# A change to a kernel

A Trainium2 kernel in raw Bass. Each change is traced through the code before it is run; then its result is given, and at the end why.

## The inputs

From the reference program:

~~~python
kernel_name = 'mk_conv_seq_d4_conv_nchw16_2bd185'
~~~

The reference program's inputs, by name, type and shape:

~~~text
x: float32 [8, 16, 512, 512]
L0_conv_w1: float32 [16, 16, 3, 3]
L0_conv_b1: float32 [16]
L0_conv_w2: float32 [16, 16, 3, 3]
L0_conv_b2: float32 [16]
L1_conv_W: float32 [16, 16, 3, 3]
L1_conv_b: float32 [16]
L2_conv_alpha_param: float32 []
L2_conv_beta_param: float32 []
L3_conv_weight: float32 [16, 16, 3, 3]
L3_conv_gamma: float32 [16]
L3_conv_beta: float32 [16]
~~~

## The kernel

This version passes the check below. Parts that the changes do not touch are left out, as marked.

~~~python
import numpy as np
import concourse.bass as bass
from concourse import mybir
from contextlib import ExitStack, contextmanager
F32 = mybir.dt.float32
F32R = mybir.dt.float32r
I32 = mybir.dt.int32
ACT = mybir.ActivationFunctionType
ALU = mybir.AluOpType
AX = mybir.AxisListType
SIDE = 512
P = 128
STEPS = 10
IMAGES = 4
STACK = IMAGES * SIDE
VALID = P - 4
BLOCKS = -(-(STACK - 4) // VALID)
ITEMS = (BLOCKS + 1) // 2
INNER = SIDE - 2
# ... lines 20 to 32 left out
def surface_constants():
# ... lines 34 to 39 left out
    for t, block in enumerate(sets):
        for p in range(P):
            row = VALID * block + p
            if (p < 2 and block > 0) or p >= P - 2 or row >= STACK:
                continue
            inner = min(max(row % SIDE, 1), SIDE - 2)
            for m, kernel in enumerate(kernels):
                half = len(kernel) // 2
                for tap in range(-half, half + 1):
                    if 0 <= inner + tap < SIDE:
                        source = row - row % SIDE + inner + tap - VALID * block
                        mats[source, t, m, p] = kernel[tap + half]
    masks = np.zeros((P, 4), np.float32)
    masks[2:P - 2, 0], masks[2:P - 2, 1] = 0.7, 0.3
    masks[0:P - 2, 2], masks[0:P - 2, 3] = 0.7, 0.3
# ... lines 55 to 66 stand in the diff
        masks = sb("masks", [P, 4])
        coef = sb("coef", [P, 6])
        cst = sb("cst", [P, 4])
        u = sb("u", [P, BLOCKS, SIDE])
        xst = sb("xst", [P, 4, SIDE])
        ost = sb("ost", [P, 4, SIDE])
        hi = sb("hi", [P, 5, SIDE + 2], F32R)
        lo = sb("lo", [P, 5, SIDE + 2], F32R)
        T = {}
        for name in ("px", "ga", "gb", "rs", "cs", "g", "w", "rt", "x1", "x2", "x3", "kd", "hd"):
            T[name] = sb("t_" + name, [P, 2 if clip or name in SINGLE else 5 if name in OWN_LAST else 4, INNER])
# ... lines 78 to 81 left out
        psum = ctx.enter_context(nc.psum_tensor(tag + "psum", [P, 8, 512], F32))
# ... lines 83 to 87 left out
        S = {n: sem(n) for n in names}
        seam = [sem(f"seam{k}") for k in range(ITEMS)]
        edge = {b // 2: sem(f"edge{b}") for b in EDGE_BLOCKS}
        x_in = [sem("x_in_even"), sem("x_in_odd")]
        stored = [sem(f"stored{i}") for i in range(4)]
# ... lines 93 to 95 left out
        def place(size, k):
            first = 4 if size == 5 and k == ITEMS - 1 else 2 * (k % 2) if size > 2 else 0
# ... lines 98 to 108 left out
        def ps(q, k):
            at = banks(q, k)
# ... lines 111 to 123 left out
        block = ctx.enter_context(nc.Block())
# ... lines 125 to 127 left out
        def _(sp):
# ... lines 129 to 135 left out
            def load(g, k):
                for b in range(2 * k, 2 * k + nb(k)):
                    rows = min(P, STACK - VALID * b)
# ... lines 139 to 221 left out
        def _(act):
# ... lines 223 to 234 left out
            def step(n0, t, g, first, final):
                def ux_copy(k, n):
                    act.wait_ge(S["mm_ux"], n + 1)
                    act.wait_ge(S["w"], old("px", n, k, first))
                    nc.scalar.activation(tile("px", k), ps("ux", k), ACT.Copy).then_inc(S["px"], 1)
                def next_hi(k, n):
                    nxt = (k + 1) % ITEMS
                    split_hi(n + 1, t + (nxt == 0), nxt, first and nxt > 0)
                def uy_square(k, n):
                    act.wait_ge(S["qc" if clip else "mm_uy"], n + 1)
                    act.wait_ge(S["x1"], old("gb", n, k, first))
                    act.wait_ge(S["g"], old("gb", n, k, first))
                    nc.scalar.activation(tile("gb", k), tile("qc", k) if clip else ps("uy", k), ACT.Square).then_inc(S["gb"], 1)
                def ux_square(k, n):
                    act.wait_ge(S["px"], n + 1)
                    act.wait_ge(S["x2"], old("ga", n, k, first))
                    act.wait_ge(S["g"], old("ga", n, k, first))
                    nc.scalar.activation(tile("ga", k), tile("px", k), ACT.Square).then_inc(S["ga"], 1)
                def uxx_copy(k, n):
                    act.wait_ge(S["mm_uxx"], n + 1)
                    act.wait_ge(S["rt"], old("rs", n, k, first))
                    nc.scalar.activation(tile("rs", k), ps("uxx", k), ACT.Copy).then_inc(S["rs"], 1)
                def uxy_square(k, n):
                    act.wait_ge(S["sc" if clip else "mm_uxy"], n + 1)
                    act.wait_ge(S["num1"], old("cs", n, k, first))
                    nc.scalar.activation(tile("cs", k), tile("sc", k) if clip else ps("uxy", k), ACT.Square).then_inc(S["cs"], 1)
                def gauss_square(k, n):
                    act.wait_ge(S["g"], n + 1)
                    act.wait_ge(S["k0"], old("kd", n, k, first))
                    nc.scalar.activation(tile("kd", k), tile("g", k), ACT.Square, bias=cst[:, 0:1]).then_inc(S["kd1"], 1)
                def gauss_log(k, n):
                    act.wait_ge(S["kd1"], n + 1)
                    nc.scalar.activation(tile("kd", k), tile("kd", k), ACT.Ln, bias=cst[:, 2:3]).then_inc(S["kd2"], 1)
                def gauss_exp(k, n):
                    act.wait_ge(S["kd2"], n + 1)
                    nc.scalar.activation(tile("kd", k), tile("kd", k), ACT.Exp, scale=-1.0).then_inc(S["rk"], 1)
                def mean_log(k, n):
                    act.wait_ge(S["g"], n + 1)
                    act.wait_ge(S["h0"], old("hd", n, k, first))
                    nc.scalar.activation(tile("hd", k), tile("g", k), ACT.Ln, bias=cst[:, 1:2]).then_inc(S["hd1"], 1)
                def mean_exp(k, n):
                    act.wait_ge(S["hd1"], n + 1)
                    nc.scalar.activation(tile("hd", k), tile("hd", k), ACT.Exp, scale=1.5, bias=cst[:, 3:4]).then_inc(S["hd2"], 1)
                def mean_log2(k, n):
                    act.wait_ge(S["hd2"], n + 1)
                    nc.scalar.activation(tile("hd", k), tile("hd", k), ACT.Ln, bias=cst[:, 2:3]).then_inc(S["hd3"], 1)
                def mean_exp2(k, n):
                    act.wait_ge(S["hd3"], n + 1)
                    nc.scalar.activation(tile("hd", k), tile("hd", k), ACT.Exp, scale=-1.0).then_inc(S["rh"], 1)
                def scaled_input(k, n):
                    for j in range(nb(k)):
                        m = 2 if 2 * k + j == 0 else 0
                        s = xst[:, 2 * (k % 2) + j, :]
                        act.wait_ge(x_in[k % 2], 16 * (g * slot_uses(k % 2 * 2) + g * slot_uses(k % 2 * 2 + 1) + k - k % 2 + nb(k)))
# ... lines 289 to 309 stand in the diff
            pe.wait_ge(S["mats_r"], n_sets)
            def free(q, k, n):
                if k == 0:
                    who = {"ux": [("ux", 1), ("uy", 1)], "uy": [("uyy", 1)], "uxx": [("uxy", 1)],
                           "uyy": [("uxx", 1), ("uyy", 1)], "uxy": [("ux", 0)]}[q]
                elif k == ITEMS - 1:
                    who = {"ux": [("uxy", 2)], "uy": [("uxy", 2)], "uxx": [("uxx", 1)], "uyy": [("uxx", 1)],
                           "uxy": [("uyy", 1)]}[q]
                elif k % 2 == 0:
# ... lines 319 to 328 left out
            with pe.Fori(0, groups * STEPS) as t:
                n0 = pe.snap(t * ITEMS)
                for k in range(ITEMS):
                    n = n0 + k
                    for q in ORDER:
# ... lines 334 to 337 left out
                        for j in range(nb(k)):
# ... lines 339 to 341 left out
                            for i, (part, shift, m) in enumerate(todo):
                                last = nc.tensor.matmul(psum[:, banks(q, k) + j, 0:INNER], mats[:, mset, m, :],
# ... lines 344 to 347 left out
        def _(pool):
            pool.wait_ge(S["coefs"], 4)
            def step(n0, t, g, first, final):
# ... lines 351 to 365 left out
        def _(dve):
# ... lines 367 to 393 left out
            def step(n0, t, g, first, final):
# ... lines 395 to 401 left out
                def next_lo(k, n):
                    nxt = (k + 1) % ITEMS
                    split_lo(n + 1, t + (nxt == 0), nxt)
                def term_uxx(k, n):
                    dve.wait_ge(S["rs"], n + 1)
                    dve.wait_ge(S["x"], old("x1", n, k, first))
                    V.scalar_tensor_tensor(out=tile("x1", k), in0=tile("gb", k), scalar=1.0, in1=tile("rs", k) if clip else ps("uxx", k),
                                           op0=ALU.add, op1=ALU.mult).then_inc(S["x1"], 1)
                def terms_uyy(k, n):
# ... lines 411 to 418 left out
                def term_uxy(k, n):
# ... lines 420 to 425 left out
                def mean_sum(k, n):
                    dve.wait_ge(S["x12"], n + 1)
                    dve.wait_ge(S["x3"], n + 1)
                    V.tensor_tensor(out=tile("x3", k), in0=tile("x3", k), in1=tile("x1", k), op=ALU.add).then_inc(S["x"], 1)
                def gauss(k, n):
                    dve.wait_ge(S["num1"], n + 1)
                    dve.wait_ge(S["rk"], n + 1)
                    V.tensor_tensor(out=tile("rt", k), in0=tile("rt", k), in1=tile("kd", k), op=ALU.mult).then_inc(S["k0"], 1)
                def gauss_clip(k, n):
                    dve.wait_ge(S["k0"], n + 1)
                    V.tensor_scalar(tile("rt", k), tile("rt", k), 5.0, -5.0, ALU.min, ALU.max).then_inc(S["k1"], 1)
                def mean(k, n):
                    dve.wait_ge(S["x"], n + 1)
                    dve.wait_ge(S["rh"], n + 1)
                    V.scalar_tensor_tensor(out=tile("x3", k), in0=tile("x3", k), scalar=coef[:, 3:4], in1=tile("hd", k),
                                           op0=ALU.mult, op1=ALU.mult).then_inc(S["h0"], 1)
                def mean_clip(k, n):
                    dve.wait_ge(S["h0"], n + 1)
                    V.tensor_scalar(tile("x3", k), tile("x3", k), coef[:, 4:5], coef[:, 5:6], ALU.min, ALU.max).then_inc(S["h1"], 1)
                def both(k, n):
                    dve.wait_ge(S["h1"], n + 1)
                    dve.wait_ge(S["k1"], n + 1)
                    V.scalar_tensor_tensor(out=tile("x3", k), in0=tile("rt", k), scalar=coef[:, 2:3], in1=tile("x3", k),
                                           op0=ALU.mult, op1=ALU.add).then_inc(S["d"], 1)
                def both_clip(k, n):
                    dve.wait_ge(S["d"], n + 1)
                    V.tensor_scalar(tile("x3", k), tile("x3", k), 1.0, -1.0, ALU.min, ALU.max).then_inc(S["d1"], 1)
                def update(k, n):
# ... lines 454 to 459 left out
                def side_columns(k, n):
                    dve.wait_ge(S["un"], n + 1)
                    rows = u[:, 2 * k:2 * k + nb(k), :]
                    V.tensor_copy(rows[:, :, 0:SIDE:SIDE - 1], rows[:, :, 1:SIDE - 1:SIDE - 3]).then_inc(S["u"], 1)
                def output(k, n):
                    for j in range(nb(k)):
# ... lines 466 to 468 left out
                        done = g * BLOCKS + b
                        dve.wait_ge(S["u"], n + 1)
                        dve.wait_ge(S["x3s"], done + 1)
                        dve.wait_ge(stored[slot], 16 * (g * slot_uses(slot) + k // 2))
                        V.scalar_tensor_tensor(out=o, in0=u[:, b, :], scalar=masks[:, m:m + 1], in1=xst[:, slot, :],
                                               op0=ALU.mult, op1=ALU.add).then_inc(S["out"], 1)
                        dve.wait_ge(S["out"], done + 1)
                        V.tensor_reduce(peak[:, bass.ds(g * BLOCKS + b, 1)], o, AX.X, ALU.max,
                                        apply_absolute_value=True).then_inc(S["peak"], 1)
                if clip:
                    for k in range(ITEMS):
                        n = n0 + k
                        clipped("px", "ux", n, k, ["w", "ga"])
                        clipped("qc", "uy", n, k, ["w", "gb"])
                        next_lo(k, n)
                        product_uxuy(k, n)
                        clipped("rs", "uxx", n, k, ["rt", "x1"])
                        dve.wait_ge(S["gb"], n + 1)
                        term_uxx(k, n)
# ... lines 488 to 519 stand in the diff
        self.semaphore = semaphore
        self.nc, self.name, self.src, self.dst, self.zeros, self.taps, self.batches = nc, name, src, dst, zeros, taps, batches
        self.bias, self.center, self.cst, self.peak, self.stats = bias, center, cst, peak, stats
        self.per_step, self.magic, self.gain, self.shift = per_step, magic, gain, shift
        with ExitStack() as self.ctx:
            self.xin = self.sb("xin", [P, 2, 2, UNIT, SIDE + 2], self.in_dt)
# ... lines 526 to 538 stand in the diff
    def sem(self, name):
        return self.semaphore(f"{self.name}_{name}")
    def sems(self, name):
# ... lines 542 to 622 stand in the diff
        self.out = self.sb("out", [P, 2, UNIT, SIDE])
        self.bank_read = self.done
# ... lines 625 to 689 stand in the diff
        self.bank_read, self.measured = self.done, self.sems("measured")
# ... lines 691 to 697 stand in the diff
    def vector(self, dve):
        self.pads(self.xin)
        def body(i, h):
            dve.wait_ge(self.done[h], i + 1)
            self.nc.vector.tensor_reduce(self.peak[:, bass.ds(2 * i + h, 1)], self.out[:, h], AX.XY, ALU.max,
# ... lines 703 to 708 stand in the diff
        self.scaled, self.rounded = self.sems("scaled"), self.sems("rounded")
        self.input_read, self.operand_ready, self.ready_each = self.scaled, self.rounded, 1
        if self.dst is not None:
            self.out = self.sb("out", [P, 2, UNIT, SIDE])
# ... lines 713 to 750 stand in the diff
    made = []
    def sem(name):
        made.append(nc.alloc_semaphore(name))
        return made[-1]
    yield sem
    nc.clear_and_free_semaphores(made)
    nc.all_engine_barrier()
def surface_either_way(nc, bound, u_in, u_out, mats, masks, alpha, beta, peak, groups):
    far = nc.values_load(bound[0:1, 0:1], min_val=0, max_val=1)
    with nc.If(far):
        with phase(nc) as sem:
            surface_phase(nc, sem, u_in, u_out, mats, masks, alpha, beta, peak, groups, True)
    with nc.Else():
        with phase(nc) as sem:
            surface_phase(nc, sem, u_in, u_out, mats, masks, alpha, beta, peak, groups, False)
def network(nc, x, w1, w2, w_posit, w_quant, vectors, alpha, beta, zeros, zeros16, average, mats, masks, out,
            batches=BATCH):
    shape = [BATCH, CH, SIDE, SIDE]
# ... lines 769 to 772 left out
    groups = batches * CH // IMAGES
    flat = lambda t: t.rearrange("b c r w -> (b c r) w")
    TAPS_SHAPE = [P, 2, 3, P]
    with ExitStack() as ctx:
        sb = lambda name, shp, dt=F32: ctx.enter_context(nc.sbuf_tensor(name, shp, dt))
        vec = sb("vec", [P, 5])
        cst = sb("cst", [P, 4])
        rates = sb("rates", [P, 2])
        avg = sb("avg", [P, P])
        scale = sb("scale", [P, 16])
# ... lines 783 to 795 stand in the diff
            taps_p = hb("taps_p", TAPS_SHAPE, BF16)
            tmp = [hb(f"tmp{i}", TAPS_SHAPE) for i in range(4)]
            with phase(nc) as sem:
                cleared, w_loaded, chain, reduced, w_peak = (sem(f"weights_{n}") for n in ("cleared", "loaded", "chain", "reduced", "peak"))
                with nc.Block() as block:
# ... lines 801 to 808 stand in the diff
                        sp.dma_start(avg[:], average).then_inc(w_loaded, 16)
                    @block.gpsimd
                    def _(pool):
                        pool.wait_ge(w_peak, 1)
                        nc.gpsimd.partition_all_reduce(scale[:, 1:2], scale[:, 0:1], P, bass.bass_isa.ReduceOp.max).then_inc(reduced, 1)
                    @block.vector
                    def _(dve):
                        V = nc.vector
                        for tile in (taps1, taps2, tapsp, tapsf):
                            V.memset(tile[:], 0.0).then_inc(cleared, 1)
                        for i, v in enumerate((-63.5 * 2 ** 23, MAGIC, 1e-5, 0.0)):
                            last = V.memset(cst[:, i:i + 1], v)
                        last.then_inc(cleared, 1)
                        dve.wait_ge(w_loaded, n_weights)
                        z, ki, po, sc = tmp
# ... lines 824 to 826 left out
                        V.tensor_scalar(ki[:].bitcast(I32), z[:].bitcast(I32), 24, None, ALU.logical_shift_right).then_inc(chain, 1)
                        dve.wait_ge(chain, 5)
                        V.tensor_scalar(po[:].bitcast(I32), po[:], 146.0 * 2 ** 23, 150.5 * 2 ** 23, ALU.add, ALU.min).then_inc(chain, 1)
                        V.tensor_scalar(sc[:].bitcast(I32), z[:].bitcast(I32), 0x7F800000, None, ALU.bitwise_and).then_inc(chain, 1)
                        dve.wait_ge(chain, 7)
                        V.scalar_tensor_tensor(out=sc[:], in0=po[:], scalar=-1.0, in1=sc[:], op0=ALU.add, op1=ALU.mult).then_inc(chain, 1)
                        dve.wait_ge(chain, 8)
                        V.tensor_tensor(out=z[:], in0=z[:], in1=sc[:], op=ALU.add).then_inc(chain, 1)
                        dve.wait_ge(chain, 9)
                        V.tensor_tensor(out=z[:], in0=z[:], in1=sc[:], op=ALU.subtract).then_inc(chain, 1)
                        dve.wait_ge(chain, 10)
                        V.scalar_tensor_tensor(out=taps_p[:], in0=z[:], scalar=0.5, in1=tapsp[:], op0=ALU.mult, op1=ALU.mult).then_inc(chain, 1)
                        V.tensor_reduce(scale[:, 0:1], tapsf[:, 0], AX.XY, ALU.max, apply_absolute_value=True).then_inc(w_peak, 1)
                        dve.wait_ge(reduced, 1)
                        V.tensor_scalar(scale[:, 2:3], scale[:, 1:2], 1.0 / 127.0, None, ALU.mult).then_inc(chain, 1)
# ... lines 842 to 848 left out
                    def _(act):
                        z, ki, po, sc = tmp
# ... lines 851 to 858 left out
                ReluConv(nc, sem, "relu", x, hidden, zeros, taps1, batches, bias=vec[:, 0:1])
# ... lines 860 to 862 left out
                BiasConv(nc, sem, "bias", posits, surface, zeros16, taps_p, batches, bias=vec[:, 2:3], peak=peak)
        with phase(nc) as sem:
            u_peak, u_all, u_bound = (sem(f"bound_{n}") for n in ("peak", "all", "done"))
            with nc.Block() as block:
                @block.gpsimd
                def _(pool):
# ... lines 869 to 871 left out
                def _(dve):
# ... lines 873 to 885 left out
        with phase(nc) as sem:
            v_peak, v_all, chain = (sem(f"step_{n}") for n in ("peak", "all", "chain"))
            with nc.Block() as block:
                @block.gpsimd
                def _(pool):
# ... lines 891 to 901 left out
        with ExitStack() as tail:
            tb = lambda name, shp, dt=F32: tail.enter_context(nc.sbuf_tensor(name, shp, dt))
# ... lines 904 to 908 left out
            with phase(nc) as sem:
                chain, averaged, root = (sem(f"mean_{n}") for n in ("chain", "averaged", "root"))
                with nc.psum_tensor("mean_ps", [P, 2], F32) as mean_ps, nc.Block() as block:
# ... lines 912 to 945 left out
                QuantConv(nc, sem, "last", smoothed, out, zeros, taps_q, batches, per_step=scale[:, 7:8], magic=cst[:, 1:2],
                          gain=fin[:, 10:11], shift=fin[:, 11:12])
# ... lines 948 to 972 left out
~~~

## The check

Each version is built for the chip and then run in the instruction-level simulator with its race detector on. The run must end, and the outputs must be finite and agree with the reference within bounds. A version can fail by a data race, a semaphore race, a deadlock, NaN or inf, wrong values, a read of memory that it has not written, or a refusal by the build. The simulator fills memory that was never written with NaN and refuses most reads of bytes that still belong to an earlier tile.

## Change 1, to the kernel above

~~~diff
--- before.py
+++ after.py
@@ -55,12 +55,10 @@
     return mats.reshape(P, -1), masks
 def surface_phase(nc, semaphore, u_in, u_out, mats_in, masks_in, alpha_in, beta_in, peak, groups, clip):
     ctx = ExitStack()
-    sb = lambda name, shape, dt=F32: ctx.enter_context(nc.sbuf_tensor(f"{name}{int(clip)}", shape, dt))
-    tag = f"c{int(clip)}_"
-    made = {}
+    sb = lambda name, shape, dt=F32: ctx.enter_context(nc.sbuf_tensor(f"flow_{name}_{int(clip)}", shape, dt))
+    tag = "bounded_" if clip else "free_"
     def sem(name):
-        made[name] = semaphore(tag + name)
-        return made[name]
+        return semaphore(tag + name)
     with ctx:
         n_sets = 1 + len(EDGE_BLOCKS)
         mats = sb("mats", [P, n_sets, N_MAT, P], F32R)
@@ -289,21 +287,50 @@
                         nc.scalar.activation(s, s, ACT.Copy, scale=masks[:, m + 1:m + 2]).then_inc(S["x3s"], 1)
                 if clip:
                     for k in range(ITEMS):
-                        for part in (next_hi, uy_square, ux_square, uxy_square,
-                                     gauss_square, gauss_log, gauss_exp, mean_log, mean_exp, mean_log2, mean_exp2):
-                            part(k, n0 + k)
+                        item = (k, n0 + k)
+                        next_hi(*item)
+                        uy_square(*item)
+                        ux_square(*item)
+                        uxy_square(*item)
+                        gauss_square(*item)
+                        gauss_log(*item)
+                        gauss_exp(*item)
+                        mean_log(*item)
+                        mean_exp(*item)
+                        mean_log2(*item)
+                        mean_exp2(*item)
                         if final:
-                            scaled_input(k, n0 + k)
+                            scaled_input(*item)
                     return
                 for k in range(ITEMS + final):
-                    now = (k, n0 + k) if k < ITEMS else None
                     before = ((k - 1) % ITEMS, n0 + k - 1) if k or not first else None
-                    for part, item in ((gauss_square, before), (ux_copy, now), (mean_log, before), (next_hi, now),
-                                       (gauss_log, before), (uy_square, now), (mean_exp, before), (ux_square, now),
-                                       (gauss_exp, before), (uxx_copy, now), (mean_log2, before), (mean_exp2, before),
-                                       (scaled_input, before if final and k else None), (uxy_square, now)):
-                        if item:
-                            part(*item)
+                    if before:
+                        gauss_square(*before)
+                    if k < ITEMS:
+                        ux_copy(k, n0 + k)
+                    if before:
+                        mean_log(*before)
+                    if k < ITEMS:
+                        next_hi(k, n0 + k)
+                    if before:
+                        gauss_log(*before)
+                    if k < ITEMS:
+                        uy_square(k, n0 + k)
+                    if before:
+                        mean_exp(*before)
+                    if k < ITEMS:
+                        ux_square(k, n0 + k)
+                    if before:
+                        gauss_exp(*before)
+                    if k < ITEMS:
+                        uxx_copy(k, n0 + k)
+                    if before:
+                        mean_log2(*before)
+                        mean_exp2(*before)
+                    if final and k:
+                        scaled_input(*before)
+                    if k < ITEMS:
+                        uxy_square(k, n0 + k)
             steps_of(act, step)
         @block.tensor
         def _(pe):
@@ -488,32 +515,57 @@
                         clipped("tc", "uyy", n, k, ["rt", "x2"])
                         terms_uyy(k, n)
                         clipped("sc", "uxy", n, k, ["cs", "x3"])
-                        for part in (term_uxy, mean_sum, gauss, mean, gauss_clip, mean_clip, both, both_clip, update, side_columns):
-                            part(k, n)
+                        term_uxy(k, n)
+                        mean_sum(k, n)
+                        gauss(k, n)
+                        mean(k, n)
+                        gauss_clip(k, n)
+                        mean_clip(k, n)
+                        both(k, n)
+                        both_clip(k, n)
+                        update(k, n)
+                        side_columns(k, n)
                         if final:
                             output(k, n)
                     return
                 for k in range(ITEMS + final):
-                    now = (k, n0 + k) if k < ITEMS else None
                     before = ((k - 1) % ITEMS, n0 + k - 1) if k or not first else None
-                    for part, item in ((next_lo, now), (product_uxuy, now), (term_uxx, now), (terms_uyy, now),
-                                       (gauss, before), (mean, before), (gauss_clip, before), (mean_clip, before),
-                                       (term_uxy, now), (both, before), (mean_sum, now), (update, before),
-                                       (side_columns, before), (output, before if final and k else None)):
-                        if item:
-                            part(*item)
+                    if k < ITEMS:
+                        next_lo(k, n0 + k)
+                        product_uxuy(k, n0 + k)
+                        term_uxx(k, n0 + k)
+                        terms_uyy(k, n0 + k)
+                    if before:
+                        gauss(*before)
+                        mean(*before)
+                        gauss_clip(*before)
+                        mean_clip(*before)
+                    if k < ITEMS:
+                        term_uxy(k, n0 + k)
+                    if before:
+                        both(*before)
+                    if k < ITEMS:
+                        mean_sum(k, n0 + k)
+                    if before:
+                        update(*before)
+                        side_columns(*before)
+                    if final and k:
+                        output(*before)
             steps_of(dve, step)
 BF16 = mybir.dt.bfloat16
 BATCH, CH = 8, 16
 ROWS = P // CH
-UNIT = 2
-UNITS = SIDE // (ROWS * UNIT)
+UNIT = 4
+STEP = ROWS * UNIT
+UNITS = SIDE // STEP
 PAIRS = UNITS // 2
 EDGE = 2 * CH
+SHIFTS = (1, 0, 2)
 MAGIC = 1.5 * 2.0 ** 23
 class Conv:
     in_dt = F32
-    extra_loads = 0
+    spread = True
+    stores = 16 * UNIT
     sync_stores = True
     def __init__(self, nc, semaphore, name, src, dst, zeros, taps, batches=BATCH,
                  bias=None, center=None, cst=None, peak=None, stats=None, per_step=None, magic=None, gain=None, shift=None):
@@ -526,13 +578,18 @@
             self.psum = self.ctx.enter_context(nc.psum_tensor(f"{name}_psum", [P, 2, UNIT, SIDE], F32))
             self.padded, self.loaded, self.products = self.sem("padded"), self.sems("loaded"), self.sems("products")
             self.bank_read, self.done, self.stored = self.sems("bank_read"), self.sems("done"), self.sems("stored")
-            self.operand, self.operand_ready, self.ready_each = self.xin, self.loaded, 16 * UNIT * (3 + self.extra_loads)
+            self.loads = 16 * (UNIT + 3)
+            self.operand, self.operand_ready, self.ready_each = self.xin, self.loaded, self.loads
+            if self.spread:
+                self.spreads = self.sems("spreads")
+                self.operand_ready, self.ready_each = self.spreads, len(SHIFTS) - 1
             self.input_read = self.products
             self.make()
             self.block = self.ctx.enter_context(nc.Block())
             self.block.sync(self.sync)
             self.block.tensor(self.tensor)
             self.block.scalar(self.scalar)
+            self.block.gpsimd(self.gpsimd)
             self.block.vector(self.vector)
     def sb(self, name, shape, dt=F32):
         return self.ctx.enter_context(self.nc.sbuf_tensor(f"{self.name}_{name}", shape, dt))
@@ -542,81 +599,110 @@
         return [self.sem(name + "0"), self.sem(name + "1")]
     def make(self):
         pass
-    def rows_of(self, t, b, first, n):
-        return t[bass.ds(b, 1), :, bass.ds(first, n), :].rearrange("a c r w -> (a r) c w")
-    def load_more(self, sp, b, r0, h, j):
+    def tile_rows(self, t, b, row):
+        return t[bass.ds(b, 1), :, bass.ds(row, ROWS), :].rearrange("a c r w -> (a r) c w")
+    def edge_rows(self, b, row, n):
+        return self.src[bass.ds(b, 1), :, bass.ds(row, n, ROWS), :].rearrange("a c j w -> (a c) j w")
+    def load_more(self, sp, i, b, row, h):
         pass
     def sync(self, sp):
-        xin, src, loaded = self.xin, self.src, self.loaded
+        xin, loaded = self.xin, self.loaded
         sp.wait_ge(self.padded, 2)
-        step = ROWS * UNIT
         def unit(i, b, row, h, first=False, last=False):
             sp.wait_ge(self.input_read[h], i)
-            self.wait_more(sp, i, h)
             for j in range(UNIT):
-                r0 = row + ROWS * j
-                sp.dma_start(xin[:, h, 0, j, 1:SIDE + 1], self.rows_of(src, b, r0, ROWS)).then_inc(loaded[h], 16)
-                top = self.zeros if first and j == 0 else self.rows_of(src, b, r0 - 1, 1)
-                sp.dma_start(xin[0:CH, h, 1, j, 1:SIDE + 1], top).then_inc(loaded[h], 16)
-                low = self.zeros if last and j == UNIT - 1 else self.rows_of(src, b, r0 + ROWS, 1)
-                sp.dma_start(xin[CH:EDGE, h, 1, j, 1:SIDE + 1], low).then_inc(loaded[h], 16)
-                self.load_more(sp, b, r0, h, j)
+                sp.dma_start(xin[:, h, 0, j, 1:SIDE + 1], self.tile_rows(self.src, b, row + ROWS * j)).then_inc(loaded[h], 16)
+            for j, n in ((0, 1), (1, UNIT - 1)) if h == 0 else ((0, UNIT),):
+                rows = self.zeros if first and j == 0 else self.edge_rows(b, row - 1 + ROWS * j, n)
+                sp.dma_start(xin[0:CH, h, 1, j:j + n, 1:SIDE + 1], rows).then_inc(loaded[h], 16)
+            for j, n in ((0, UNIT - 1), (UNIT - 1, 1)) if h == 1 else ((0, UNIT),):
+                rows = self.zeros if last and j > 0 else self.edge_rows(b, row + ROWS * (j + 1), n)
+                sp.dma_start(xin[CH:EDGE, h, 1, j:j + n, 1:SIDE + 1], rows).then_inc(loaded[h], 16)
         def output(i, b, row, h):
             if self.dst is not None and self.sync_stores:
                 self.store(sp, i, b, row, h)
         with sp.Fori(0, self.batches) as b:
             i0 = sp.snap(b * PAIRS)
+            unit(i0, b, 0, 0, first=True)
+            unit(i0, b, STEP, 1)
+            self.load_more(sp, i0, b, 0, 0)
+            with sp.Fori(1, PAIRS - 1) as i:
+                row = sp.snap(2 * STEP * i)
+                unit(i0 + i, b, row, 0)
+                self.load_more(sp, i0 + i - 1, b, row - STEP, 1)
+                output(i0 + i - 1, b, row - 2 * STEP, 0)
+                unit(i0 + i, b, row + STEP, 1)
+                self.load_more(sp, i0 + i, b, row, 0)
+                output(i0 + i - 1, b, row - STEP, 1)
+            row = SIDE - 2 * STEP
+            unit(i0 + PAIRS - 1, b, row, 0)
+            self.load_more(sp, i0 + PAIRS - 2, b, row - STEP, 1)
+            output(i0 + PAIRS - 2, b, row - 2 * STEP, 0)
+            unit(i0 + PAIRS - 1, b, row + STEP, 1, last=True)
+            self.load_more(sp, i0 + PAIRS - 1, b, row, 0)
+            output(i0 + PAIRS - 2, b, row - STEP, 1)
+            self.load_more(sp, i0 + PAIRS - 1, b, row + STEP, 1)
             for h in range(2):
-                unit(i0, b, h * step, h, first=(h == 0))
-            with sp.Fori(1, PAIRS - 1) as i:
-                row = sp.snap(2 * step * i)
-                for h in range(2):
-                    output(i0 + i - 1, b, row + (h - 2) * step, h)
-                    unit(i0 + i, b, row + h * step, h)
-            row = SIDE - 2 * step
-            for h in range(2):
-                output(i0 + PAIRS - 2, b, row + (h - 2) * step, h)
-                unit(i0 + PAIRS - 1, b, row + h * step, h, last=(h == 1))
-            for h in range(2):
-                output(i0 + PAIRS - 1, b, row + h * step, h)
+                output(i0 + PAIRS - 1, b, row + h * STEP, h)
         if self.dst is not None:
             for h in range(2):
-                sp.wait_ge(self.stored[h], 16 * UNIT * self.batches * PAIRS)
-    def wait_more(self, sp, i, h):
-        pass
+                sp.wait_ge(self.stored[h], self.stores * self.batches * PAIRS)
     def store(self, eng, i, b, row, h):
         eng.wait_ge(self.done[h], i + 1)
         for j in range(UNIT):
-            eng.dma_start(self.rows_of(self.dst, b, row + ROWS * j, ROWS), self.out[:, h, j, :]).then_inc(self.stored[h], 16)
+            eng.dma_start(self.tile_rows(self.dst, b, row + ROWS * j), self.out[:, h, j]).then_inc(self.stored[h], 16)
     def units_and_stores(self, act, body):
         with act.Fori(0, self.batches) as b:
             with act.Fori(0, PAIRS) as pair:
                 i = act.snap(b * PAIRS + pair)
                 for h in range(2):
                     body(i, h)
-                    self.store(act, i, b, act.snap((2 * pair + h) * (ROWS * UNIT)), h)
+                    self.store(act, i, b, act.snap((2 * pair + h) * STEP), h)
     def units(self, eng, body):
         with eng.Fori(0, self.batches * PAIRS) as i:
             for h in range(2):
                 body(i, h)
+    def units_staggered(self, eng, body):
+        n = self.batches * PAIRS
+        body((0, 0), None)
+        with eng.Fori(0, n - 1) as i:
+            body((i, 1), (i, 0))
+            body((i + 1, 0), (i, 1))
+        body((n - 1, 1), (n - 1, 0))
+        body(None, (n - 1, 1))
     def tensor(self, pe):
+        mm = self.nc.tensor.matmul
         def body(i, h):
             pe.wait_ge(self.operand_ready[h], self.ready_each * (i + 1))
             pe.wait_ge(self.bank_read[h], i)
             for j in range(UNIT):
-                for s, k in ((0, P), (1, EDGE)):
+                for kw in range(3):
+                    mm(self.psum[:, h, j, :], self.taps[:, 0, kw, :], self.operand[:, h, 0, j, kw:kw + SIDE],
+                       start=(kw == 0), stop=False)
+                if self.spread:
+                    n = EDGE * len(SHIFTS)
+                    last = mm(self.psum[:, h, j, :], self.taps[0:n, 1, 0, :], self.operand[0:n, h, 1, j, 1:SIDE + 1],
+                              start=False, stop=True)
+                else:
                     for kw in range(3):
-                        last = self.nc.tensor.matmul(self.psum[:, h, j, :], self.taps[0:k, s, kw, :],
-                                                     self.operand[0:k, h, s, j, kw:kw + SIDE],
-                                                     start=(s == 0 and kw == 0), stop=(s == 1 and kw == 2))
+                        last = mm(self.psum[:, h, j, :], self.taps[:, 1, kw, :],
+                                  self.operand[:, h, 1, j, kw:kw + SIDE], start=False, stop=(kw == 2))
             last.then_inc(self.products[h], 1)
         self.units(pe, body)
     def pads(self, tile):
         self.nc.vector.memset(tile[:, :, 1, :, :], 0.0).then_inc(self.padded, 1)
         self.nc.vector.memset(tile[:, :, 0, :, 0:SIDE + 2:SIDE + 1], 0.0).then_inc(self.padded, 1)
+    def spread_edges(self, eng, copy, i, h):
+        eng.wait_ge(self.loaded[h], self.loads * (i + 1))
+        for place, kw in enumerate(SHIFTS):
+            if place:
+                copy(self.xin[EDGE * place:EDGE * (place + 1), h, 1, :, 1:SIDE + 1],
+                     self.xin[0:EDGE, h, 1, :, kw:kw + SIDE]).then_inc(self.spreads[h], 1)
     def vector(self, dve):
         self.pads(self.xin)
     def scalar(self, act):
+        pass
+    def gpsimd(self, pool):
         pass
 class ReluConv(Conv):
     def make(self):
@@ -625,65 +711,120 @@
     def scalar(self, act):
         def body(i, h):
             act.wait_ge(self.products[h], i + 1)
-            act.wait_ge(self.stored[h], 16 * UNIT * i)
+            act.wait_ge(self.stored[h], self.stores * i)
             self.nc.scalar.activation(self.out[:, h], self.psum[:, h], ACT.Relu, bias=self.bias).then_inc(self.done[h], 1)
         self.units(act, body)
+    def vector(self, dve):
+        self.pads(self.xin)
+        self.units(dve, lambda i, h: self.spread_edges(dve, self.nc.vector.tensor_copy, i, h))
 class PositConv(Conv):
-    extra_loads = 1
     sync_stores = False
     def make(self):
         sb = self.sb
         self.x = sb("x", [P, 2, UNIT, SIDE])
-        self.z, self.sign, self.ki, self.po, self.sc = (sb(n, [P, 2, UNIT, SIDE]) for n in ("z", "sign", "ki", "po", "sc"))
+        self.z, self.po, self.sc = (sb(n, [P, 2, UNIT, SIDE]) for n in ("z", "po", "sc"))
+        self.sign = sb("sign", [P, 2, UNIT, SIDE], BF16)
         self.out = sb("out", [P, 2, UNIT, SIDE], BF16)
         self.steps = {n: self.sems(n) for n in ("y", "sg", "z", "zc", "k", "ak", "po", "sc", "mg", "r1", "r2")}
         self.bank_read = self.steps["y"]
-    def load_more(self, sp, b, r0, h, j):
-        sp.dma_start(self.x[:, h, j, :], self.rows_of(self.center, b, r0, ROWS)).then_inc(self.loaded[h], 16)
-    def wait_more(self, sp, i, h):
+        self.x_loaded = self.sems("x_loaded")
+    def load_more(self, sp, i, b, row, h):
         sp.wait_ge(self.steps["z"][h], i)
         sp.wait_ge(self.steps["sg"][h], i)
+        for j in range(UNIT):
+            sp.dma_start(self.x[:, h, j], self.tile_rows(self.center, b, row + ROWS * j)).then_inc(self.x_loaded[h], 16)
     def scalar(self, act):
         A = self.nc.scalar.activation
         S = self.steps
-        def body(i, h):
+        def signs(i, h):
             y = self.x[:, h]
             act.wait_ge(S["y"][h], i + 1)
             act.wait_ge(self.done[h], i)
             A(self.z[:, h], y, ACT.Abs, scale=2.0).then_inc(S["z"][h], 1)
             A(self.sign[:, h], y, ACT.Sign).then_inc(S["sg"][h], 1)
             act.wait_ge(S["k"][h], i + 1)
-            A(self.po[:, h], self.ki[:, h].bitcast(I32), ACT.Abs, scale=float(2 ** 23), bias=self.cst[:, 0:1]).then_inc(S["ak"][h], 1)
-        self.units_and_stores(act, body)
+            po = self.po[:, h]
+            A(po, po.bitcast(I32), ACT.Abs, scale=float(2 ** 23), bias=self.cst[:, 0:1]).then_inc(S["ak"][h], 1)
+        def spread(i, h):
+            self.spread_edges(act, lambda to, rows: A(to, rows, ACT.Copy), i, h)
+        def image(b, last):
+            i0 = b * PAIRS
+            def pair_of(i, row, more):
+                signs(i, 1)
+                if more:
+                    spread(i + 1, 1)
+                self.store(act, i, b, row, 0)
+            signs(i0, 0)
+            spread(i0 + 1, 0)
+            with act.Fori(0, PAIRS - 2) as pair:
+                i, row = i0 + pair, act.snap(pair * (2 * STEP))
+                pair_of(i, row, True)
+                signs(i + 1, 0)
+                spread(i + 2, 0)
+                self.store(act, i, b, row + STEP, 1)
+            i, row = i0 + (PAIRS - 2), SIDE - 4 * STEP
+            pair_of(i, row, True)
+            signs(i + 1, 0)
+            if not last:
+                spread(i + 2, 0)
+            self.store(act, i, b, row + STEP, 1)
+            i, row = i0 + (PAIRS - 1), SIDE - 2 * STEP
+            pair_of(i, row, not last)
+            self.store(act, i, b, row + STEP, 1)
+        spread(0, 0)
+        spread(0, 1)
+        if self.batches > 1:
+            with act.Fori(0, self.batches - 1) as b:
+                image(b, False)
+        image(self.batches - 1, True)
     def vector(self, dve):
         V = self.nc.vector
         S = self.steps
         self.pads(self.xin)
-        def body(i, h):
-            z, ki, po, sc, y = self.z[:, h], self.ki[:, h], self.po[:, h], self.sc[:, h], self.x[:, h]
+        def total(i, h):
+            y = self.x[:, h]
             dve.wait_ge(self.products[h], i + 1)
+            dve.wait_ge(self.x_loaded[h], 16 * UNIT * (i + 1))
             V.scalar_tensor_tensor(out=y, in0=self.psum[:, h], scalar=self.bias, in1=y, op0=ALU.add, op1=ALU.add).then_inc(S["y"][h], 1)
+        def exponent(i, h):
+            z, po, sc = self.z[:, h], self.po[:, h], self.sc[:, h]
             dve.wait_ge(S["z"][h], i + 1)
             V.tensor_scalar(z, z, 2.0 ** -11, 2.0 ** 13, ALU.max, ALU.min).then_inc(S["zc"][h], 1)
             dve.wait_ge(S["zc"][h], i + 1)
-            V.tensor_scalar(ki.bitcast(I32), z.bitcast(I32), 24, None, ALU.logical_shift_right).then_inc(S["k"][h], 1)
+            dve.wait_ge(S["mg"][h], i)
+            V.tensor_scalar(po.bitcast(I32), z.bitcast(I32), 24, None, ALU.logical_shift_right).then_inc(S["k"][h], 1)
+            dve.wait_ge(S["r2"][h], i)
             V.tensor_scalar(sc.bitcast(I32), z.bitcast(I32), 0x7F800000, None, ALU.bitwise_and).then_inc(S["sc"][h], 1)
+        def constant(i, h):
+            z, po, sc = self.z[:, h], self.po[:, h], self.sc[:, h]
             dve.wait_ge(S["ak"][h], i + 1)
             V.tensor_scalar(po.bitcast(I32), po, 146.0 * 2 ** 23, 150.5 * 2 ** 23, ALU.add, ALU.min).then_inc(S["po"][h], 1)
             dve.wait_ge(S["po"][h], i + 1)
             dve.wait_ge(S["sc"][h], i + 1)
             V.scalar_tensor_tensor(out=sc, in0=po, scalar=-1.0, in1=sc, op0=ALU.add, op1=ALU.mult).then_inc(S["mg"][h], 1)
+        def rounded(i, h):
+            z, sc = self.z[:, h], self.sc[:, h]
             dve.wait_ge(S["mg"][h], i + 1)
             V.tensor_tensor(out=z, in0=z, in1=sc, op=ALU.add).then_inc(S["r1"][h], 1)
             dve.wait_ge(S["r1"][h], i + 1)
             V.tensor_tensor(out=z, in0=z, in1=sc, op=ALU.subtract).then_inc(S["r2"][h], 1)
             dve.wait_ge(S["r2"][h], i + 1)
             dve.wait_ge(S["sg"][h], i + 1)
-            dve.wait_ge(self.stored[h], 16 * UNIT * i)
+            dve.wait_ge(self.stored[h], self.stores * i)
             V.scalar_tensor_tensor(out=self.out[:, h], in0=z, scalar=0.5, in1=self.sign[:, h], op0=ALU.mult, op1=ALU.mult).then_inc(self.done[h], 1)
-        self.units(dve, body)
+        def body(now, before):
+            if now:
+                total(*now)
+            if before:
+                constant(*before)
+            if now:
+                exponent(*now)
+            if before:
+                rounded(*before)
+        self.units_staggered(dve, body)
 class BiasConv(Conv):
     in_dt = BF16
+    spread = False
     sync_stores = False
     def make(self):
         self.out = self.sb("out", [P, 2, UNIT, SIDE])
@@ -691,7 +832,7 @@
     def scalar(self, act):
         def body(i, h):
             act.wait_ge(self.products[h], i + 1)
-            act.wait_ge(self.stored[h], 16 * UNIT * i)
+            act.wait_ge(self.stored[h], self.stores * i)
             act.wait_ge(self.measured[h], i)
             self.nc.scalar.activation(self.out[:, h], self.psum[:, h], ACT.Identity, bias=self.bias).then_inc(self.done[h], 1)
         self.units_and_stores(act, body)
@@ -703,6 +844,7 @@
                                          apply_absolute_value=True).then_inc(self.measured[h], 1)
         self.units(dve, body)
 class QuantConv(Conv):
+    spread = False
     def make(self):
         self.t = self.sb("t", [P, 2, 2, UNIT, SIDE + 2])
         self.operand = self.sb("q", [P, 2, 2, UNIT, SIDE + 2], BF16)
@@ -713,38 +855,44 @@
             self.bank_read = self.sems("relu")
     def scalar(self, act):
         A = self.nc.scalar.activation
-        last = self.batches * PAIRS
         def scale(i, h):
-            act.wait_ge(self.loaded[h], self.loads_each * (i + 1))
+            act.wait_ge(self.loaded[h], self.loads * (i + 1))
             act.wait_ge(self.rounded[h], i)
             A(self.t[:, h], self.xin[:, h], ACT.Identity, scale=self.per_step, bias=self.magic).then_inc(self.scaled[h], 1)
-        def body(i, h):
-            scale(i, h)
-            if self.dst is not None:
-                act.wait_ge(self.products[h], i + 1)
-                act.wait_ge(self.stored[h], 16 * UNIT * i)
-                A(self.out[:, h], self.psum[:, h], ACT.Relu, scale=self.gain, bias=self.shift).then_inc(self.bank_read[h], 1)
-        self.units(act, body)
-    loads_each = 16 * UNIT * 3
+        def relu(i, h):
+            act.wait_ge(self.products[h], i + 1)
+            act.wait_ge(self.stored[h], self.stores * i)
+            A(self.out[:, h], self.psum[:, h], ACT.Relu, scale=self.gain, bias=self.shift).then_inc(self.bank_read[h], 1)
+        def body(now, before):
+            if now:
+                scale(*now)
+            if before and self.dst is not None:
+                relu(*before)
+        self.units_staggered(act, body)
     def vector(self, dve):
         V = self.nc.vector
         self.pads(self.xin)
-        def body(i, h):
+        def whole(i, h):
             dve.wait_ge(self.scaled[h], i + 1)
             dve.wait_ge(self.products[h], i)
             V.tensor_scalar(self.operand[:, h], self.t[:, h], MAGIC, None, ALU.subtract).then_inc(self.rounded[h], 1)
-            if self.dst is None:
-                dve.wait_ge(self.products[h], i + 1)
-                for j in range(UNIT):
-                    at = bass.ds(6 * (2 * UNIT * i + UNIT * h + j), 6)
-                    last = V.bn_stats(self.stats[:, at], self.psum[:, h, j, :])
-                last.then_inc(self.bank_read[h], 1)
-            else:
-                dve.wait_ge(self.bank_read[h], i + 1)
-                V.tensor_scalar(self.out[:, h], self.out[:, h], 6.0, None, ALU.min).then_inc(self.done[h], 1)
-        self.units(dve, body)
-CONVS = ("w1", "w2", "W", "weight")
-STEP_ROWS = ((0, "b1"), (1, "b2"), (2, "b"), (3, "gamma"), (4, "beta"))
+        def statistics(i, h):
+            dve.wait_ge(self.products[h], i + 1)
+            for j in range(UNIT):
+                at = bass.ds(6 * (2 * UNIT * i + UNIT * h + j), 6)
+                last = V.bn_stats(self.stats[:, at], self.psum[:, h, j, :])
+            last.then_inc(self.bank_read[h], 1)
+        def bound(i, h):
+            dve.wait_ge(self.bank_read[h], i + 1)
+            V.tensor_scalar(self.out[:, h], self.out[:, h], 6.0, None, ALU.min).then_inc(self.done[h], 1)
+        def body(now, before):
+            if now:
+                whole(*now)
+            if before and self.dst is None:
+                statistics(*before)
+            elif before:
+                bound(*before)
+        self.units_staggered(dve, body)
 LIMIT, RATES = 9.8, 0.199
 @contextmanager
 def phase(nc):
@@ -783,13 +931,20 @@
         far = sb("far", [P, 1], I32)
         peak = sb("peak", [P, BLOCKS * BATCH * CH // IMAGES])
         taps_q = sb("taps_q", TAPS_SHAPE, BF16)
-        def banded(sp, tile, w, done):
+        def banded(sp, tile, w, spread, done):
             for o in range(ROWS):
                 for r in range(max(o - 1, 0), min(o + 2, ROWS)):
                     sp.dma_start(tile[CH * r:CH * (r + 1), 0, :, CH * o:CH * (o + 1)], w[r - o + 1]).then_inc(done, 16)
-            sp.dma_start(tile[0:CH, 1, :, 0:CH], w[0]).then_inc(done, 16)
-            sp.dma_start(tile[CH:EDGE, 1, :, P - CH:P], w[2]).then_inc(done, 16)
-        n_weights = 4 * 16 * (3 * ROWS) + 4 * 16
+            if spread:
+                for place, kw in enumerate(SHIFTS):
+                    at = EDGE * place
+                    sp.dma_start(tile[at:at + CH, 1, 0, 0:CH], w[0][:, kw, :]).then_inc(done, 16)
+                    sp.dma_start(tile[at + CH:at + EDGE, 1, 0, P - CH:P], w[2][:, kw, :]).then_inc(done, 16)
+            else:
+                sp.dma_start(tile[0:CH, 1, :, 0:CH], w[0]).then_inc(done, 16)
+                sp.dma_start(tile[CH:EDGE, 1, :, P - CH:P], w[2]).then_inc(done, 16)
+        n_own, n_spread, n_plain = 3 * ROWS - 2, 2 * len(SHIFTS), 2
+        n_weights = 16 * (4 * n_own + 2 * n_spread + 2 * n_plain + 4)
         with ExitStack() as head:
             hb = lambda name, shp, dt=F32: head.enter_context(nc.sbuf_tensor(name, shp, dt))
             taps1, taps2, tapsp, tapsf = (hb(n, TAPS_SHAPE) for n in ("taps1", "taps2", "tapsp", "tapsf"))
@@ -801,8 +956,8 @@
                     @block.sync
                     def _(sp):
                         sp.wait_ge(cleared, 4)
-                        for tile, w in ((taps1, w1), (taps2, w2), (tapsp, w_posit), (tapsf, w_quant)):
-                            banded(sp, tile, w, w_loaded)
+                        for tile, w, spread in ((taps1, w1, True), (taps2, w2, True), (tapsp, w_posit, False), (tapsf, w_quant, False)):
+                            banded(sp, tile, w, spread, w_loaded)
                         sp.dma_start(vec[:], vectors).then_inc(w_loaded, 16)
                         for i, rate in enumerate((alpha, beta)):
                             sp.dma_start(rates[:, i:i + 1], rate.rearrange("(a b) -> a b", a=1).to_broadcast([P, 1])).then_inc(w_loaded, 16)
~~~

### Trace

1. Diff in order.
 - Surface phase: new tensor names, new semaphore tags, `made` dropped. The ACT and DVE part loops are unrolled.
 - Constants: `UNIT` 2→4, so `STEP`=32, `UNITS`=16, `PAIRS`=8. `SHIFTS`, `spread` and `stores`=64 are new.
 - `Conv`: `loads`=112, `spreads`, a gpsimd body, `edge_rows`, a new load order, `units_staggered`, a 96-row edge matmul, `spread_edges`.
 - `ReluConv`: DVE spreads.
 - `PositConv`: `ki` folded into `po`, BF16 `sign`, `x_loaded`, a hand-ordered ACT stream, staggered DVE.
 - `BiasConv`: `spread=False`.
 - `QuantConv`: staggered ACT and DVE.
 - Weights: spread tap layout, new `n_weights`. `CONVS` and `STEP_ROWS` are gone.

2. Surface unrolling. The old tuple order on ACT was gauss_square(before), ux_copy(now), mean_log, next_hi, gauss_log, uy_square, mean_exp, ux_square, gauss_exp, uxx_copy, mean_log2, mean_exp2, scaled_input, uxy_square. The new text has the same order and guards. With `final and k`, `before` is never None, since k≥1. DVE also matches: term_uxy, both, mean_sum, update, side_columns, output. Whether a left-out line uses `made` cannot be seen.

3. Space. PSUM `[P,2,4,512]` F32 is 16384 B, all 8 banks, with one bank per (h, j). PositConv SBUF: xin 32896 + x 16384 + three tiles 49152 + sign 8192 + out 8192 = 114816 B, far below the limit beside the small persistent tiles. QuantConv is smaller.

4. Load counts. Main loads are 4. For h=0, top gives (0,1),(1,3) and low gives one, so 7 in all. For h=1, top is one and low gives (0,3),(3,1), again 7. 16·7=112 equals `16 * (UNIT + 3)`. The top row of j is row+8j-1 and the low row is row+8j+8. The last unit has row 480, reads low rows 488, 496, 504, and uses zeros for j=3. All are in bounds.

5. Spread taps. Place 0 holds kw=1 unshifted. Place 1 copies columns 0..511, so column 0 comes from the pad. Place 2 copies columns 2..513. The matmul reads partitions 0:96 at 1:513 with `taps[0:n,1,0,:]`, filled by `w[0][:, kw, :]` and `w[2][:, kw, :]` in the same `SHIFTS` order. The copies start at partitions 32 and 64 with one SBUF input each. Weight loads: 4·22+12+4+4=108 DMAs, as `n_weights` says. In the plain form, rows 32..127 of slot 1 meet `memset` zeros on both sides.

6. Could PE read xin before it lands? PE waits `spreads >= 2(i+1)`. Each spread follows `wait_ge(self.loaded[h], self.loads*(i+1))`, and reloading waits for `products`. Ordered.

7. PositConv buffers. `x` is reloaded after `z` and `sg` reach i, which means both ACT readers of the previous round are finished. `po` is rewritten after `mg`>=i, `sc` after `r2`>=i, and `z` after `done`>=i. `out` waits `stored`>=64·i. No unordered access is seen.

8. PositConv progress, first trips. ACT runs spread(0,0), spread(0,1), signs(0,0), spread(1,0). DVE runs total(0,0), exponent(0,0), then total(0,1), constant(0,0), exponent(0,1), rounded(0,0). SP issues unit(0,0), unit(0,1), x(0,0), unit(1,0), x(0,1), unit(1,1), x(1,0). signs(0,0) needs y0=1, which total gives; it gives z0=1 for exponent, which gives k0=1. signs(0,1) pairs with exponent(0,1) likewise. store(0,0) waits done0>=1 from rounded(0,0), which follows exponent(0,1), already served. Then ACT issues signs(1,0), spread(2,0) and only afterwards store(0,1). That order matters: rounded(0,1) stands after exponent(1,0) on DVE, and exponent(1,0) needs signs(1,0).

9. Middle trip, pair=3: signs(3,1), spread(4,1), store(3,0), signs(4,0), spread(5,0), store(3,1). Same pattern, and it advances. Pair 6 outside the loop has row 384 and again puts signs(7,0) before store(6,1).

10. Does the image boundary keep that order? `image(0, False)` ends with pair_of(7, 448, True), which is signs(7,1), spread(8,1), store(7,0), and then `self.store(act, i, b, row + STEP, 1)`, that is store(7,1). The next trip of `act.Fori(0, self.batches - 1)` begins with `signs(i0, 0)`, signs(8,0). So here the store precedes the signs.
 - store(7,1) runs `eng.wait_ge(self.done[h], i + 1)`, done1>=8. The eighth increment comes from rounded(7,1).
 - DVE places it in `body((i + 1, 0), (i, 1))` with i=7: total(8,0), constant(7,1), exponent(8,0), rounded(7,1).
 - exponent(8,0) waits `S["z"][0] >= 9`. The only increment of z0 is in signs, and its ninth is signs(8,0), behind the store's wait on ACT.
 - ACT waits for DVE and DVE waits for ACT. No other engine increments either semaphore, so the cycle is closed on every schedule where a second image exists.

11. Is there a second image? `network(..., batches=BATCH)` has BATCH=8, which gives seven trips plus the last. With a single image, `body(None, (n - 1, 1))` has no exponent and the cycle vanishes. The call is in lines left out; the printed default is 8.

12. QuantConv with dst has a similar boundary. SP issues output(7,0) and output(7,1) before unit(8,0). output(7,1) waits done1>=8, which needs relu(7,1). ACT runs `scale(*now)` for (8,0) first, waiting loaded0>=112·9, and that load sits behind SP's wait. This is a second cycle, in a later phase. Within an image SP issues unit(i,0) before it stores (i-1,1), so it advances there.

13. ReluConv at the boundary: ACT relu(7,1) does not depend on the DVE spread of (8,0), so SP's output(7,1) completes. PositConv's phase is therefore reached. BiasConv is not staggered and its ACT stores only follow its own `done`.

14. Weighing. Layout, counts, space and buffer reuse close on printed lines. The stop in PositConv between image 0 and image 1 does not depend on timing and comes before the one in `last`. The forecast is a deadlock; the remaining doubt is whether the check uses the default of eight images and what the left-out lines hold.

Verdict before the run: it deadlocks (chance of passing: 10 in 100).

### Result

The version deadlocked.

~~~text
DeadlockException: Deadlock detected!
simulate(): machine quiescent with 6 timeline(s) still parked — deadlock:
  Core 0: ACT waits for DVE, DVE waits for ACT.
  The program has branches, so an instruction said to be still to come may never run.
  Core 0: ACT is stuck at I-13213 (FusedRegOps, just before kernel.py:653): posit_done1 (Sem108) is 7 and must be >= 8. DVE I-1645 (TensorScalarPtr, kernel.py:814) adds 1 on each pass of its loop, and DVE is stuck in that loop at I-1632; 1 more instruction would add to it.
  Core 0: DVE is stuck at I-1632 (TensorScalarPtr, kernel.py:792): posit_z0 (Sem117) is 8 and must be >= 9. ACT I-1157 (Activation, kernel.py:743) adds 1 on each pass of its loop, and ACT is stuck in that loop at I-13213; 5 more instructions would add to it.
  Core 0: PE is stuck at I-1101 (EventSemaphore, just before kernel.py:680): posit_spreads0 (Sem111) is 18 and must be >= 20. ACT I-1166 (Activation, kernel.py:749) adds 1 on each pass of its loop, and ACT is stuck in that loop at I-13213; 9 more instructions would add to it.
  Core 0: PL is stuck at I-1698 (EventSemaphore, just before kernel.py:904): barrier_Pool_Activation_PE_DVE_SP_gather (Sem96) is 0 and must be >= 4. ACT I-1689 (Drain, just after kernel.py:653) would add 1, but comes 82 instructions after I-13213, where ACT is stuck; 71 more instructions would add to it.
  ... the rest is left out
~~~

## Trying a fix

Step 10 found it: `posit_done1` stays at 7, needing 8, while `posit_z0` stays at 8, needing 9; `signs(8,0)` sits behind `store(7,1)`. The repair must issue signs first across images. Step 12's hidden cycle needs the next image's first unit loaded before `output(7,1)`.

~~~diff
--- before.py
+++ after.py
@@ -622,7 +622,5 @@
             if self.dst is not None and self.sync_stores:
                 self.store(sp, i, b, row, h)
-        with sp.Fori(0, self.batches) as b:
-            i0 = sp.snap(b * PAIRS)
-            unit(i0, b, 0, 0, first=True)
+        def image(b, i0, last):
             unit(i0, b, STEP, 1)
             self.load_more(sp, i0, b, 0, 0)
@@ -643,6 +641,13 @@
             output(i0 + PAIRS - 2, b, row - STEP, 1)
             self.load_more(sp, i0 + PAIRS - 1, b, row + STEP, 1)
+            if not last:
+                unit(i0 + PAIRS, b + 1, 0, 0, first=True)
             for h in range(2):
                 output(i0 + PAIRS - 1, b, row + h * STEP, h)
+        unit(0, 0, 0, 0, first=True)
+        if self.batches > 1:
+            with sp.Fori(0, self.batches - 1) as b:
+                image(b, sp.snap(b * PAIRS), False)
+        image(self.batches - 1, (self.batches - 1) * PAIRS, True)
         if self.dst is not None:
             for h in range(2):
@@ -755,6 +760,4 @@
                     spread(i + 1, 1)
                 self.store(act, i, b, row, 0)
-            signs(i0, 0)
-            spread(i0 + 1, 0)
             with act.Fori(0, PAIRS - 2) as pair:
                 i, row = i0 + pair, act.snap(pair * (2 * STEP))
@@ -771,7 +774,12 @@
             i, row = i0 + (PAIRS - 1), SIDE - 2 * STEP
             pair_of(i, row, not last)
+            if not last:
+                signs(i + 1, 0)
+                spread(i + 2, 0)
             self.store(act, i, b, row + STEP, 1)
         spread(0, 0)
         spread(0, 1)
+        signs(0, 0)
+        spread(1, 0)
         if self.batches > 1:
             with act.Fori(0, self.batches - 1) as b:
~~~

ACT now issues signs(8,0) and spread(9,0) before store(7,1); SP can load unit(9,0) because product(8,0) needs neither. In QuantConv, unit(8,0) precedes output(7,1), so scale(8,0) and then relu(7,1) can run. Counts and buffers stay the same. The risks are the `b + 1` address, SP's second copy of the image code, and later phases not yet reached, including their numbers. A pass is more likely than not. Chance of passing: 77 in 100.

The patched version passed the check.

The run confirms that the program gets past the image boundary, and no further fault shows; the patched version was not run on a chip. The ACT hunks cure the reported cycle. Issuing the signs first is not the only order that would break it: with `rounded(*before)` ahead of `exponent(*now)` in the DVE body, `rounded(7,1)` would not wait for `signs(8,0)` (not run). The SP hunks, which no run tested alone, remove step 12's. At the boundary both outputs now follow the next image's first load, though only `output(7,1)` needs it, and its second load stays behind both, while within an image it precedes the second output.

## Why change 1 failed

The rule comes from the code: each stream runs in order, and here each awaited semaphore has one producer, which stood behind the other stream's wait. In the original kernel `self.units(dve, body)` finished a unit's `done` without waiting on the next unit, so the same store order was safe. A chip would hang too, as the Trainium skill's page on debugging hangs names unsatisfiable semaphore waits as a usual cause (not run).

The trace in hindsight. The forecast was right. Step 10 decided it. The result settles step 11's doubt: a second image does run. Step 13 is borne out too, since the Posit phase was reached. Step 12's second cycle, in `QuantConv`, follows from the printed lines, but no run showed it, because the first fault stopped the program earlier. The patched version does not have it: `unit(i0 + PAIRS, b + 1, 0, 0, first=True)` now precedes that output. Step 2's doubt about `made` rested on left-out lines; the patched version kept that removal and passed.

To carry over. When one engine's loop is staggered so that a unit finishes only after work on the next has begun, check every stream that waits for that completion, inside the loop and at its boundaries: whatever that stream itself supplies, directly or through another engine, to the staggered engine's steps ahead of that completion must be issued before the wait.
